# A change to a kernel

A Trainium2 kernel in Tile for eight cores. Each change is traced through the code before it is run; then its result is given, and at the end why.

## The reference

~~~python
import numpy as np
import jax
import jax.numpy as jnp
def _softmax(x, axis=-1):
    return jax.nn.softmax(x, axis=axis)
def _gelu(x):
    return jax.nn.gelu(x, approximate=True)
def _silu(x):
    return jax.nn.silu(x)
def _sigmoid(x):
    return jax.nn.sigmoid(x)
def _layernorm(x, axis=-1, eps=1e-05):
    m = jnp.mean(x, axis=axis, keepdims=True)
    v = jnp.var(x, axis=axis, keepdims=True)
    return (x - m) / jnp.sqrt(v + eps)
def _scatter_add(tgt, idx, src, axis=0):
    return tgt.at[idx].add(src)
def _segment_sum(src, seg, n):
    return jax.ops.segment_sum(src, seg, n)
kernel_name = 'mk_cond_seq_d1_seqx_r4_6c8ee7'
def setup_float32(seed: int=0):
    np.random.seed(seed)
    _w = jnp.asarray
    def _rec_inputs():
        import jax
        import jax.numpy as jnp
        _rk = jax.random.key(0)
        x = 1.648e-05 + 1 * jax.random.normal(jax.random.fold_in(_rk, 1), (32, 256, 288), jnp.float32)
        _lenS = 256 - jax.random.randint(jax.random.fold_in(_rk, 7), (32,), 0, max(1, 256 // 4) + 1, jnp.int32)
        _lenS2 = 256 - jax.random.randint(jax.random.fold_in(_rk, 8), (32,), 0, max(1, 256 // 4) + 1, jnp.int32)
        cond_1152 = 0.00914911 + 1.00357 * jax.random.normal(jax.random.fold_in(_rk, 11), (32, 288), jnp.float32)
        return (x, cond_1152)
    x, cond_1152 = _rec_inputs()
    def _L0_cond_setup():
        import jax, jax.numpy as jnp
        import numpy as np
        B, L, C = (8, 256, 288)
        H = 16
        D = C // H
        FF = int(C * 4.0)
        EPS = 1e-06
        def _layernorm(x):
            mu = jnp.mean(x, axis=-1, keepdims=True)
            var = jnp.mean(jnp.square(x - mu), axis=-1, keepdims=True)
            return (x - mu) * jax.lax.rsqrt(var + EPS)
        def _modulate(x, shift, scale):
            return x * (1.0 + scale) + shift
        def _attention(h, W_qkv, b_qkv, W_proj, b_proj):
            b, l, c = h.shape
            qkv = h @ W_qkv + b_qkv
            qkv = qkv.reshape(b, l, 3, H, D)
            q, k, v = (qkv[:, :, 0], qkv[:, :, 1], qkv[:, :, 2])
            scale = D ** (-0.5)
            scores = jnp.einsum('blhd,bmhd->bhlm', q * scale, k)
            attn = jax.nn.softmax(scores, axis=-1)
            o = jnp.einsum('bhlm,bmhd->blhd', attn, v).reshape(b, l, c)
            return o @ W_proj + b_proj
        key = jax.random.key(0)
        ks = jax.random.split(key, 12)
        s = 0.02
        return {'x': jax.random.normal(ks[0], (B, L, C), jnp.float32), 'c': jax.random.normal(ks[1], (B, 1, C), jnp.float32), 'W_qkv': jax.random.normal(ks[2], (C, 3 * C), jnp.float32) * s, 'b_qkv': jnp.zeros((3 * C,), jnp.float32), 'W_proj': jax.random.normal(ks[3], (C, C), jnp.float32) * s, 'b_proj': jnp.zeros((C,), jnp.float32), 'W_fc1': jax.random.normal(ks[4], (C, FF), jnp.float32) * s, 'b_fc1': jnp.zeros((FF,), jnp.float32), 'W_fc2': jax.random.normal(ks[5], (FF, C), jnp.float32) * s, 'b_fc2': jnp.zeros((C,), jnp.float32), 'W_ada': jax.random.normal(ks[6], (C, 6 * C), jnp.float32) * s, 'b_ada': jnp.zeros((6 * C,), jnp.float32)}
    _L0_cond_all = _L0_cond_setup()
    _L0_cond_in = {k: v for k, v in _L0_cond_all.items() if k in ('W_qkv', 'b_qkv', 'W_proj', 'b_proj', 'W_fc1', 'b_fc1', 'W_fc2', 'b_fc2', 'W_ada', 'b_ada')}
    del _L0_cond_all
    return {'x': x, 'cond_1152': cond_1152, 'L0_cond_W_qkv': _L0_cond_in['W_qkv'], 'L0_cond_b_qkv': _L0_cond_in['b_qkv'], 'L0_cond_W_proj': _L0_cond_in['W_proj'], 'L0_cond_b_proj': _L0_cond_in['b_proj'], 'L0_cond_W_fc1': _L0_cond_in['W_fc1'], 'L0_cond_b_fc1': _L0_cond_in['b_fc1'], 'L0_cond_W_fc2': _L0_cond_in['W_fc2'], 'L0_cond_b_fc2': _L0_cond_in['b_fc2'], 'L0_cond_W_ada': _L0_cond_in['W_ada'], 'L0_cond_b_ada': _L0_cond_in['b_ada']}
def reference_float32(x, cond_1152, L0_cond_W_qkv, L0_cond_b_qkv, L0_cond_W_proj, L0_cond_b_proj, L0_cond_W_fc1, L0_cond_b_fc1, L0_cond_W_fc2, L0_cond_b_fc2, L0_cond_W_ada, L0_cond_b_ada):
    import jax
    import jax.numpy as jnp
    def _L0_cond_ref(x, c, W_qkv, b_qkv, W_proj, b_proj, W_fc1, b_fc1, W_fc2, b_fc2, W_ada, b_ada):
        import jax, jax.numpy as jnp
        import numpy as np
        B, L, C = (8, 256, 288)
        H = 16
        D = C // H
        FF = int(C * 4.0)
        EPS = 1e-06
        def _layernorm(x):
            mu = jnp.mean(x, axis=-1, keepdims=True)
            var = jnp.mean(jnp.square(x - mu), axis=-1, keepdims=True)
            return (x - mu) * jax.lax.rsqrt(var + EPS)
        def _modulate(x, shift, scale):
            return x * (1.0 + scale) + shift
        def _attention(h, W_qkv, b_qkv, W_proj, b_proj):
            b, l, c = h.shape
            qkv = h @ W_qkv + b_qkv
            qkv = qkv.reshape(b, l, 3, H, D)
            q, k, v = (qkv[:, :, 0], qkv[:, :, 1], qkv[:, :, 2])
            scale = D ** (-0.5)
            scores = jnp.einsum('blhd,bmhd->bhlm', q * scale, k)
            attn = jax.nn.softmax(scores, axis=-1)
            o = jnp.einsum('bhlm,bmhd->blhd', attn, v).reshape(b, l, c)
            return o @ W_proj + b_proj
        ada = jax.nn.silu(c) @ W_ada + b_ada
        shift_msa, scale_msa, gate_msa, shift_mlp, scale_mlp, gate_mlp = jnp.split(ada, 6, axis=-1)
        h = _modulate(_layernorm(x), shift_msa, scale_msa)
        x = x + gate_msa * _attention(h, W_qkv, b_qkv, W_proj, b_proj)
        h = _modulate(_layernorm(x), shift_mlp, scale_mlp)
        mlp = jax.nn.gelu(h @ W_fc1 + b_fc1, approximate=True) @ W_fc2 + b_fc2
        x = x + gate_mlp * mlp
        return x
    x = _L0_cond_ref(x, cond_1152[:, None, :], L0_cond_W_qkv, L0_cond_b_qkv, L0_cond_W_proj, L0_cond_b_proj, L0_cond_W_fc1, L0_cond_b_fc1, L0_cond_W_fc2, L0_cond_b_fc2, L0_cond_W_ada, L0_cond_b_ada)
    return x
_drawn_inputs = setup_float32
def setup_float32(seed=0):
    import zlib
    import numpy as np
    out = dict(_drawn_inputs(seed))
    spreads = {'L0_cond_b_qkv': (0.0, 0.8),
     'L0_cond_b_proj': (0.0, 0.36),
     'L0_cond_b_fc1': (0.0, 0.8),
     'L0_cond_b_fc2': (0.0, 0.362),
     'L0_cond_b_ada': (0.0, 0.397)}
    factors = {'L0_cond_W_qkv': 8.0, 'L0_cond_W_proj': 5.523}
    for name, (base, spread) in spreads.items():
        noise = np.random.default_rng([zlib.crc32(name.encode()), seed]).standard_normal(out[name].shape)
        drawn = base * np.exp(spread * noise) if base else spread * noise
        out[name] = jnp.asarray(drawn.astype(out[name].dtype))
    for name, factor in factors.items():
        out[name] = (out[name] * factor).astype(out[name].dtype)
    return out
def setup_inputs():
    return {k: jnp.asarray(v).astype(jnp.bfloat16) for k, v in setup_float32(0).items()}
def reference(**inputs):
    out = reference_float32(**{k: v.astype(jnp.float32) for k, v in inputs.items()})
    return jax.tree.map(lambda v: v.astype(jnp.bfloat16), out)
~~~

## The kernel

This version passes the check below.

~~~python
from concourse import mybir
import concourse.bass as bass
from concourse.libnrt import ArmIdentity
from concourse.kernels.custom_comms.operand import get_peer_info
ET = mybir.EngineType
AF = mybir.ActivationFunctionType
ALU = mybir.AluOpType
BF = mybir.dt.bfloat16
F32 = mybir.dt.float32
NB = 4
C = 288
H = 16
D = 18
FF = 1152
NC_ARMS = 128
SHIFT = 40.0
RC_LO, RC_HI = 1e-30, 1e25
PIECES = [(0, 0, 2), (1, 0, 2), (2, 0, 2), (3, 0, 1), (3, 1, 2)]
def input_shard_spec():
    sh = ("core_a", "core_b", "hbm")
    return {"x": (sh, None, None), "cond_1152": (sh, None)}
def kernel(tc, ins, outs):
    nc = tc.nc
    x, cond = ins["x"], ins["cond_1152"]
    wqkv_d, bqkv_d = ins["L0_cond_W_qkv"], ins["L0_cond_b_qkv"]
    wproj_d, bproj_d = ins["L0_cond_W_proj"], ins["L0_cond_b_proj"]
    wfc1_d, bfc1_d = ins["L0_cond_W_fc1"], ins["L0_cond_b_fc1"]
    wfc2_d, bfc2_d = ins["L0_cond_W_fc2"], ins["L0_cond_b_fc2"]
    wada_d, bada_d = ins["L0_cond_W_ada"], ins["L0_cond_b_ada"]
    out = outs[0]
    by_logical = {a.logical: a for a in (ArmIdentity(k, n=NC_ARMS) for k in range(NC_ARMS))}
    PSUM = bass.MemoryType.PSUM
    with (
        tc.tile_pool(name="const", bufs=1) as cp,
        tc.tile_pool(name="work", bufs=2) as wp,
        tc.tile_pool(name="small", bufs=4) as sp,
        tc.tile_pool(name="dram", bufs=1, space=bass.MemoryType.DRAM) as dp,
        tc.tile_pool(name="sps", bufs=3, space=PSUM) as sps,
        tc.tile_pool(name="wps", bufs=2, space=PSUM) as wps,
    ):
        cin = cp.tile([4, C], BF, name="cin")
        xt = [cp.tile([128, 2, C], BF, name=f"xt{b}") for b in range(NB)]
        wada = cp.tile([97, 3, 6 * C], BF, name="wada")
        wqkv = cp.tile([128, 3, 3 * C], BF, name="wqkv")
        wpad = cp.tile([128, 3, 2, H, 32], BF, name="wpad")
        wproj = cp.tile([97, 3, C], BF, name="wproj")
        wfc1 = cp.tile([128, 3, FF], BF, name="wfc1")
        wfc2 = cp.tile([128, 9, C], BF, name="wfc2")
        qkb = cp.tile([128, 4, 2, 1], BF, name="qkb")
        bvb = cp.tile([128, C], BF, name="bvb")
        bf1b = cp.tile([128, 9], BF, name="bf1b")
        bf1 = cp.tile([128, 9], F32, name="bf1")
        bf2 = cp.tile([128, C], BF, name="bf2")
        warm = cp.tile([128, 512], BF, name="warm")
        ident = cp.tile([128, 128], BF, name="ident")
        mhalf = cp.tile([128, 2, 1], F32, name="mhalf")
        csT = cp.tile([97, 3, 4], BF, name="csT")
        adaT = cp.tile([128, 4, 3, 4], F32, name="adaT")
        grow = cp.tile([4, 2, C], BF, name="grow")
        gdram = dp.tile([4, 2, C], BF, name="gdram")
        gbc = cp.tile([128, NB, 2, C], BF, name="gbc")
        wpj = cp.tile([97, NB, 3, C], BF, name="wpj")
        hT = [cp.tile([128, 3, 256], BF, name=f"hT{b}") for b in range(NB)]
        h2T = [cp.tile([128, 3, 512], BF, name=f"h2T{p}") for p in range(2)]
        oT = [cp.tile([97, 3, 256], BF, name=f"oT{b}") for b in range(NB)]
        vt = [cp.tile([128, 2, H, D + 1], BF, name=f"vt{b}") for b in range(NB)]
        x2 = [cp.tile([128, 2, C], BF, name=f"x2{b}") for b in range(NB)]
        mine = [cp.tile([128, 2, C], BF, name=f"mine{b}") for b in range(NB)]
        rcall = cp.tile([128, NB, 2, H, 1], F32, name="rcall")
        ones = cp.tile([128, 1], F32, name="ones")
        every = [cp.tile([128, 7, j1 - j0, C], BF, name=f"every{b}_{j0}") for b, j0, j1 in PIECES]
        q0, q1 = nc.sync, nc.scalar
        def rows(w, p):
            return w.rearrange("(k p) n -> p k n", p=p)
        def load_split(dst, w):
            q0.dma_start(out=dst[:, 0:2, :], in_=rows(w[0:256, :], 128))
            for i in range(4):
                q0.dma_start(out=dst[32 * i:32 * i + 32, 2, :], in_=w[256:288, :])
        q1.dma_start(out=xt[0][:], in_=x[0].rearrange("(p j) c -> p j c", j=2))
        q0.dma_start(out=cin[:], in_=cond[:, :])
        q0.dma_start(out=wada[0:96, :, 0:2 * C], in_=rows(wada_d, 96)[:, :, 0:2 * C])
        q0.dma_start(out=wada[96:97, 2, :], in_=bada_d[None, :])
        load_split(wqkv, wqkv_d)
        nc.vector.memset(qkb[:], 0.0)
        for h in range(4):
            for s in range(2):
                q1.dma_start(out=qkb[32 * h:32 * h + D, :, s, 0],
                             in_=bqkv_d[s * C:(s + 1) * C].rearrange("(g h d) -> h d g", g=4, h=4)[h])
        for b in range(1, NB):
            q0.dma_start(out=xt[b][:], in_=x[b].rearrange("(p j) c -> p j c", j=2))
        q0.dma_start(out=bvb[:], in_=bqkv_d[2 * C:3 * C].partition_broadcast(128))
        q0.dma_start(out=wada[0:96, :, 2 * C:6 * C], in_=rows(wada_d, 96)[:, :, 2 * C:6 * C])
        q0.dma_start(out=wproj[0:96, :, :], in_=rows(wproj_d, 96))
        q0.dma_start(out=wproj[96:97, 2, :], in_=bproj_d[None, :])
        load_split(wfc1, wfc1_d)
        q0.dma_start(out=bf1b[:], in_=bfc1_d.rearrange("(f p) -> p f", p=128))
        q0.dma_start(out=wfc2[:], in_=rows(wfc2_d, 128))
        q0.dma_start(out=bf2[:], in_=bfc2_d[:].partition_broadcast(128))
        nc.vector.memset(warm[:], 0.0)
        nc.vector.memset(mhalf[:], -0.5)
        nc.vector.memset(ones[:], 1.0)
        nc.vector.memset(csT[96:97, 2, :], 1.0)
        nc.gpsimd.memset(ident[:], 0.0)
        nc.gpsimd.affine_select(
            out=ident[:], in_=ident[:], pattern=[[-1, 128]], compare_op=ALU.not_equal,
            fill=1.0, base=0, channel_multiplier=1,
        )
        def kk(k):
            return 97 if k == 2 else 96
        with (
            tc.collective(replica_groups=[list(range(8))], shared_outs=[e[:] for e in every], sems=len(PIECES)) as cc,
            tc.manual_schedule(engines={ET.PE, ET.Activation, ET.DVE, ET.Pool}),
        ):
            def warmup(n):
                ps = sps.tile([128, 2, 512], F32, name="ss")
                for _ in range(n):
                    nc.tensor.matmul(ps[:, 0], warm[:, 0:128], warm[:], start=True, stop=True)
            def cond_prep():
                th = sp.tile([4, C], F32, name="th")
                nc.scalar.activation(th[:], cin[:], AF.Tanh, scale=0.5)
                nc.vector.tensor_scalar(th[:], th[:], 1.0, 0.5, op0=ALU.add, op1=ALU.mult)
                cs = sp.tile([4, C], BF, name="cs")
                nc.vector.tensor_tensor(cs[:], th[:], cin[:], op=ALU.mult)
                ctp = wps.tile([96, 3, 4], BF, name="wk")
                for k in range(3):
                    nc.tensor.transpose(ctp[:, k, :], cs[:, k * 96:(k + 1) * 96], ident[0:4, 0:4])
                nc.vector.tensor_copy(csT[0:96, :, :], ctp[:])
            def ada_vec(slot, v):
                aps = wps.tile([128, 3, 4], F32, name="wk")
                spans = [(0, 128, 0, 0), (0, 128, 1, 128)] + [(32 * i, 32, 2, 256) for i in range(4)]
                for p0, m, ck, col in spans:
                    for k in range(3):
                        nc.tensor.matmul(
                            aps[p0:p0 + m, ck, :], wada[0:kk(k), k, v * C + col:v * C + col + m],
                            csT[0:kk(k), k, :], start=k == 0, stop=k == 2)
                nc.vector.tensor_scalar(adaT[:, slot], aps[:], 1.0 if slot % 2 else 0.0, None, op0=ALU.add)
            def gates():
                for gi, v in ((0, 2), (1, 5)):
                    ps = wps.tile([4, C], F32, name="wk")
                    for k in range(3):
                        nc.tensor.matmul(ps[:], csT[0:kk(k), k, :], wada[0:kk(k), k, v * C:(v + 1) * C],
                                         start=k == 0, stop=k == 2)
                    nc.vector.tensor_copy(grow[:, gi, :], ps[:])
                nc.sync.dma_start(out=gdram[:], in_=grow[:])
                nc.sync.dma_start(out=gbc[:].rearrange("p b g c -> p (b g c)"),
                                  in_=gdram[:].rearrange("b g c -> (b g c)").partition_broadcast(128))
            def fold_proj(b):
                for k in range(3):
                    nc.gpsimd.tensor_tensor(wpj[0:kk(k), b, k, :], wproj[0:kk(k), k, :],
                                            gbc[0:kk(k), b, 0, :], op=ALU.mult)
            def ln_stats(src, on_dve):
                xn = wp.tile([128, 2, 384], BF, name="xn", bufs=3)
                mv = sp.tile([128, 2, 2], F32, name="mv")
                rs = sp.tile([128, 2, 1], F32, name="rs")
                nm = sp.tile([128, 2, 1], F32, name="nm")
                for j in range(2):
                    st = sp.tile([128, 6], F32, name="st")
                    nc.vector.bn_stats(st[:], src[:, j, :])
                    nc.vector.bn_aggr(mv[:, j], st[:])
                nc.gpsimd.tensor_scalar(rs[:], mv[:, :, 1:2], 1e-6, None, op0=ALU.add)
                nc.gpsimd.tensor_tensor(rs[:], rs[:], mhalf[:], op=ALU.pow)
                if not on_dve:
                    nc.gpsimd.tensor_tensor(nm[:], mv[:, :, 0:1], rs[:], op=ALU.mult)
                    nc.gpsimd.tensor_scalar(nm[:], nm[:], -1.0, None, op0=ALU.mult)
                for j in range(2):
                    for o, i in ((xn[:, j, 0:256], src[:, j, 0:256]),
                                 (xn[:, j, 256:384].rearrange("p (r c) -> p r c", r=4),
                                  src[:, j, None, 256:288].to_broadcast([128, 4, 32]))):
                        if on_dve:
                            nc.vector.tensor_scalar(o, i, mv[:, j, 0:1], rs[:, j], op0=ALU.subtract, op1=ALU.mult)
                        else:
                            nc.gpsimd.tensor_scalar(o, i, rs[:, j], nm[:, j], op0=ALU.mult, op1=ALU.add)
                return xn
            def ln_transpose(xn, dst, b, s_sh, s_sc, ev):
                tp = wps.tile([128, 3, 256], BF, name="wk")
                for k in range(3):
                    for j in range(2):
                        nc.tensor.transpose(tp[:, k, j * 128:(j + 1) * 128], xn[:, j, k * 128:(k + 1) * 128], ident[:])
                for k in range(3):
                    if ev[k] == "a":
                        nc.scalar.activation(dst[:, k], tp[:, k, :], AF.Identity,
                                             bias=adaT[:, s_sh, k, b:b + 1], scale=adaT[:, s_sc, k, b:b + 1])
                    else:
                        nc.vector.tensor_scalar(dst[:, k], tp[:, k, :], adaT[:, s_sc, k, b:b + 1],
                                                adaT[:, s_sh, k, b:b + 1], op0=ALU.mult, op1=ALU.add)
            def h2view(b):
                return h2T[b // 2][:, :, (b % 2) * 256:(b % 2) * 256 + 256]
            def pad_weights():
                for k in range(3):
                    for s in range(2):
                        w = wqkv[:, k, s * C:s * C + 32]
                        win = bass.AP(w.tensor, w.offset, [list(w.ap[0]), [D, H], [1, 32]])
                        nc.vector.tensor_copy(wpad[:, k, s], win)
            def wcols(s, g):
                return slice(4 * g, 4 * g + 4)
            def qk_pair(b, g0, qk):
                pss = [wps.tile([128, 2, 256], F32, name="wk") for _ in range(2)]
                for s in range(2):
                    for i in range(2):
                        g = g0 + i
                        r = 32 * g
                        nc.tensor.matmul(
                            pss[i][:, s, :], wpad[r:r + 32, 2, s, 4 * g:4 * g + 4].rearrange("p h d -> p (h d)"),
                            hT[b][r:r + 32, 2, :], start=True, stop=False)
                    for i in range(2):
                        g = g0 + i
                        for k in range(2):
                            nc.tensor.matmul(
                                pss[i][:, s, :], wpad[:, k, s, 4 * g:4 * g + 4].rearrange("p h d -> p (h d)"),
                                hT[b][:, k, :], start=False, stop=k == 1)
                for i in range(2):
                    g = g0 + i
                    nc.vector.tensor_tensor(qk[:, g], pss[i][:], qkb[:, g].to_broadcast([128, 2, 256]), op=ALU.add)
            def v_proj(b):
                pss = [wps.tile([128, C], F32, name="wk") for _ in range(2)]
                for j in range(2):
                    r = 32 * j
                    nc.tensor.matmul(pss[j][:], hT[b][r:r + 32, 2, j * 128:(j + 1) * 128],
                                     wqkv[r:r + 32, 2, 2 * C:3 * C], start=True, stop=False)
                for j in range(2):
                    for k in range(2):
                        nc.tensor.matmul(pss[j][:], hT[b][:, k, j * 128:(j + 1) * 128],
                                         wqkv[:, k, 2 * C:3 * C], start=False, stop=k == 1)
                    nc.vector.tensor_tensor(
                        vt[b][:, j, :, 0:D], pss[j][:].rearrange("p (h d) -> p h d", h=H),
                        bvb[:].rearrange("p (h d) -> p h d", h=H), op=ALU.add)
            def score_group(qk, pt, g):
                sss = [sps.tile([128, 2, 2, 256], F32, name="ss") for _ in range(2)]
                for kt in range(2):
                    for i in range(4):
                        r = 32 * i
                        nc.tensor.matmul(
                            sss[i // 2][:, i % 2, kt, :], qk[r:r + D, g, 1, kt * 128:(kt + 1) * 128],
                            qk[r:r + D, g, 0, :], start=True, stop=True)
                for i in range(2):
                    h0 = 4 * g + 2 * i
                    nc.scalar.activation(pt[:, h0:h0 + 2], sss[i][:], AF.Exp, bias=-SHIFT, scale=D ** -0.5)
            def pv(b, j, pt, osb):
                ops = wps.tile([128, H, D + 1], F32, name="wk")
                for h in range(H):
                    for kt in range(2):
                        nc.tensor.matmul(
                            ops[:, h, :], pt[:, h, kt, j * 128:(j + 1) * 128], vt[b][:, kt, h, :],
                            start=kt == 0, stop=kt == 1)
                rc = rcall[:, b, j]
                nc.vector.reciprocal(rc, ops[:, :, D:D + 1])
                nc.vector.tensor_tensor(
                    osb[:, j, :].rearrange("p (h d) -> p h d", h=H), ops[:, :, 0:D],
                    rc.to_broadcast([128, H, D]), op=ALU.mult)
            def o_transpose(b, osb):
                tp = wps.tile([96, 3, 256], BF, name="wk")
                for k in range(3):
                    for j in range(2):
                        nc.tensor.transpose(tp[:, k, j * 128:(j + 1) * 128], osb[:, j, k * 96:(k + 1) * 96], ident[:])
                nc.vector.tensor_copy(oT[b][0:96, :, :], tp[:])
            def proj(b):
                for j in range(2):
                    ps = wps.tile([128, C], F32, name="wk")
                    for k in range(3):
                        nc.tensor.matmul(
                            ps[:], oT[b][0:kk(k), k, j * 128:(j + 1) * 128],
                            wpj[0:kk(k), b, k, :], start=k == 0, stop=k == 2)
                    nc.vector.tensor_tensor(x2[b][:, j, :], ps[:], xt[b][:, j, :], op=ALU.add)
            def unsafe_count():
                lim = sp.tile([128, NB * 2 * H], F32, name="lim")
                cnt = sp.tile([128, 1], F32, name="cnt")
                rcf = rcall[:].rearrange("p b j h o -> p (b j h o)")
                nc.vector.tensor_scalar(lim[:], rcf, RC_LO, RC_HI, op0=ALU.max, op1=ALU.min)
                nc.vector.scalar_tensor_tensor(lim[:], lim[:], 1.0, rcf, op0=ALU.mult, op1=ALU.not_equal,
                                               accum_out=cnt[:])
                ps = wps.tile([1, 1], F32, name="wk")
                nc.tensor.matmul(ps[:], cnt[:], ones[:], start=True, stop=True)
                flag = sp.tile([1, 1], mybir.dt.int32, name="flag")
                nc.vector.tensor_copy(flag[:], ps[:])
                return nc.values_load(flag[0:1, 0:1], min_val=0, max_val=NB * 2 * H * 128,
                                      skip_runtime_bounds_check_because="a count of tile elements")
            def exact_batch(b):
                qk = wp.tile([128, 4, 2, 256], BF, name="qk")
                qk_pair(b, 0, qk)
                qk_pair(b, 2, qk)
                pt = wp.tile([128, H, 2, 256], BF, name="pt")
                for h in range(H):
                    r, g = 32 * (h % 4), h // 4
                    for j in range(2):
                        ps = wps.tile([128, 256], F32, name="wk")
                        nc.tensor.matmul(ps[:], qk[r:r + D, g, 0, j * 128:(j + 1) * 128], qk[r:r + D, g, 1, :],
                                         start=True, stop=True)
                        mx = sp.tile([128, 1], F32, name="mx")
                        nc.vector.tensor_reduce(mx[:], ps[:], axis=mybir.AxisListType.X, op=ALU.max)
                        nc.vector.tensor_scalar(mx[:], mx[:], -(D ** -0.5), None, op0=ALU.mult)
                        pr = wp.tile([128, 256], BF, name="pr")
                        nc.scalar.activation(pr[:], ps[:], AF.Exp, bias=mx[:], scale=D ** -0.5)
                        tp = wps.tile([128, 2, 128], BF, name="wk")
                        for kt in range(2):
                            nc.tensor.transpose(tp[:, kt, :], pr[:, kt * 128:(kt + 1) * 128], ident[:])
                        nc.vector.tensor_copy(pt[:, h, :, j * 128:(j + 1) * 128], tp[:])
                ob = wp.tile([128, 2, C], BF, name="osb")
                pv(b, 0, pt, ob)
                pv(b, 1, pt, ob)
                o_transpose(b, ob)
                proj(b)
                ln_transpose(ln_stats(x2[b], True), h2view(b), b, 2, 3, "ddd")
            def fc1_quad(p, f0, n, gl):
                pss = [sps.tile([128, 2, 512], F32, name="ss") for _ in range((n + 1) // 2)]
                for f in range(f0, f0 + n):
                    i = f - f0
                    for k in range(2):
                        nc.tensor.matmul(pss[i // 2][:, i % 2], wfc1[:, k, f * 128:(f + 1) * 128], h2T[p][:, k, :],
                                         start=k == 0, stop=False)
                for f in range(f0, f0 + n):
                    i = f - f0
                    r = 32 * i
                    nc.tensor.matmul(pss[i // 2][:, i % 2], wfc1[r:r + 32, 2, f * 128:(f + 1) * 128],
                                     h2T[p][r:r + 32, 2, :], start=False, stop=True)
                for f in range(f0, f0 + n):
                    i = f - f0
                    nc.scalar.activation(gl[:, f, :], pss[i // 2][:, i % 2], AF.Gelu_apprx_tanh, bias=bf1[:, f:f + 1])
            def fc2_tile(b, j, gl):
                t0 = (b % 2) * 256 + j * 128
                ps = wps.tile([128, C], F32, name="wk")
                for f in range(9):
                    nc.tensor.matmul(ps[:], gl[:, f, t0:t0 + 128], wfc2[:, f, :], start=f == 0, stop=f == 8)
                tmp = wp.tile([128, C], BF, name="tmp")
                nc.vector.tensor_tensor(tmp[:], ps[:], bf2[:], op=ALU.add)
                tm2 = wp.tile([128, C], BF, name="tm2")
                nc.vector.tensor_tensor(tm2[:], tmp[:], gbc[:, b, 1, :], op=ALU.mult)
                nc.vector.tensor_tensor(mine[b][:, j, :], tm2[:], x2[b][:, j, :], op=ALU.add)
            def exchange(i):
                b, j0, j1 = PIECES[i]
                orows = out.rearrange("(r b) (p j) c -> b p r j c", b=NB, j=2)[b][:, :, j0:j1]
                mv_ = mine[b][:, j0:j1]
                for arm in tc.SwitchCoreId([ET.Pool, ET.SP], n=NC_ARMS):
                    rank = arm.logical % 8
                    base = arm.logical - rank
                    if rank:
                        info = get_peer_info(arm.pa, by_logical[base].pa)
                        cc.remote_dma(
                            every[i][:, rank - 1], mv_,
                            remote_sem=cc.sems[i], pid=info.peer_pid, routing_id=info.peer_routing_id,
                            dma_engine_mask=info.peer_dma_mask)
                    else:
                        total = sum(
                            bin(get_peer_info(by_logical[base + r].pa, arm.pa).peer_dma_mask).count("1")
                            for r in range(1, 8))
                        nc.sync.dma_start(out=orows[:, 0], in_=mv_)
                        if i == 0:
                            cc.wait_entry_barrier(synchronizes=[e[:] for e in every])
                        cc.wait_inc(cc.sems[i], total, acquire=[every[i][:]])
                        nc.sync.dma_start(out=orows[:, 1:8], in_=every[i][:])
            warmup(8)
            xns = [None] * NB
            xns[0] = ln_stats(xt[0], True)
            cond_prep()
            ada_vec(1, 1)
            ada_vec(0, 0)
            ln_transpose(xns[0], hT[0], 0, 0, 1, "ada")
            for b in range(NB):
                nc.gpsimd.memset(vt[b][:, :, :, D:D + 1], 1.0)
            pad_weights()
            qks = [wp.tile([128, 4, 2, 256], BF, name="qk")]
            qk_pair(0, 0, qks[0])
            xns[1] = ln_stats(xt[1], False)
            pts, osb = [], None
            for b in range(NB):
                pt = wp.tile([128, H, 2, 256], BF, name="pt")
                pts.append(pt)
                qk = qks[b]
                if b + 1 < NB:
                    qks.append(wp.tile([128, 4, 2, 256], BF, name="qk"))
                for g in range(4):
                    score_group(qk, pt, g)
                    if g == 0:
                        if b == 0:
                            qk_pair(0, 2, qk)
                            ln_transpose(xns[1], hT[1], 1, 0, 1, "ddd")
                        v_proj(b)
                        if b:
                            osb = wp.tile([128, 2, C], BF, name="osb")
                            pv(b - 1, 0, pts[b - 1], osb)
                            if b + 2 < NB:
                                xns[b + 2] = ln_stats(xt[b + 2], False)
                        else:
                            xns[2] = ln_stats(xt[2], False)
                    elif g == 1:
                        if b:
                            pv(b - 1, 1, pts[b - 1], osb)
                            if b + 2 < NB:
                                ln_transpose(xns[b + 2], hT[b + 2], b + 2, 0, 1, "ddd")
                            if b == 3:
                                xns[0] = ln_stats(x2[0], False)
                                xns[1] = ln_stats(x2[1], False)
                        else:
                            gates()
                            ada_vec(3, 4)
                            ada_vec(2, 3)
                            nc.gpsimd.memset(oT[0][96:97, 2, :], 1.0)
                            nc.gpsimd.memset(oT[1][96:97, 2, :], 1.0)
                            nc.gpsimd.memset(oT[2][96:97, 2, :], 1.0)
                            nc.gpsimd.memset(oT[3][96:97, 2, :], 1.0)
                            nc.vector.tensor_copy(bf1[:], bf1b[:])
                    elif g == 2:
                        if b + 1 < NB:
                            qk_pair(b + 1, 0, qks[b + 1])
                        if b:
                            o_transpose(b - 1, osb)
                        else:
                            ln_transpose(xns[2], hT[2], 2, 0, 1, "ddd")
                            fold_proj(0)
                            fold_proj(1)
                        if b == 3:
                            ln_transpose(xns[0], h2view(0), 0, 2, 3, "ddd")
                    elif g == 3:
                        if b:
                            proj(b - 1)
                        if b + 1 < NB:
                            qk_pair(b + 1, 2, qks[b + 1])
                        if b == 1:
                            fold_proj(2)
                            fold_proj(3)
                        if b == 3:
                            ln_transpose(xns[1], h2view(1), 1, 2, 3, "ddd")
            gls = [wp.tile([128, 9, 512], BF, name="gl") for _ in range(2)]
            osb = wp.tile([128, 2, C], BF, name="osb")
            xns[2] = ln_stats(x2[2], False)
            fc1_quad(0, 0, 4, gls[0])
            pv(3, 0, pts[3], osb)
            pv(3, 1, pts[3], osb)
            fc1_quad(0, 4, 4, gls[0])
            o_transpose(3, osb)
            ln_transpose(xns[2], h2view(2), 2, 2, 3, "ddd")
            fc1_quad(0, 8, 1, gls[0])
            proj(3)
            xns[3] = ln_stats(x2[3], True)
            ln_transpose(xns[3], h2view(3), 3, 2, 3, "ddd")
            with tc.If(unsafe_count() > 0):
                for b in range(NB):
                    exact_batch(b)
                fc1_quad(0, 0, 4, gls[0])
                fc1_quad(0, 4, 4, gls[0])
                fc1_quad(0, 8, 1, gls[0])
            for b in range(2):
                for j in range(2):
                    fc2_tile(b, j, gls[0])
                exchange(b)
            fc1_quad(1, 0, 4, gls[1])
            fc1_quad(1, 4, 4, gls[1])
            fc1_quad(1, 8, 1, gls[1])
            fc2_tile(2, 0, gls[1])
            fc2_tile(2, 1, gls[1])
            exchange(2)
            fc2_tile(3, 0, gls[1])
            exchange(3)
            fc2_tile(3, 1, gls[1])
            exchange(4)
~~~

## The check

Each version is built for the chip and then run in the instruction-level simulator with its race detector on. The run must end, and the outputs must be finite and agree with the reference within bounds. A version can fail by a data race, a semaphore race, a deadlock, NaN or inf, wrong values, a read of memory that it has not written, or a refusal by the build. The simulator fills memory that was never written with NaN and refuses most reads of bytes that still belong to an earlier tile. Tile gives a tile its slot at its first write; tiles of one tag take their slots in the order in which the code first writes them, while other ready work may be reordered; a deadlock over slots is found when the kernel is built. The race detector takes semaphore waits and drains, with what follows from them, as order. Queue order serves between TensorE's matmuls and transposes, except in the row-tile case below; on another engine it does not order a compute instruction's write after an earlier compute instruction's read, whatever the distance. It also counts as data races, when nothing orders them, two engines on one PSUM bank and 32-partition quadrant, reads included; two matmuls from different row tiles of one tiling mode into one bank and quadrant; and two Pool instructions in which different Q7 cores both read or both write the same 16 partitions, the cores being counted from each operand's start partition. A wait on an engine's compute instruction covers its earlier compute instructions. Most reads of SBUF or PSUM bytes last written under another tensor's name are refused, padding included.

## Change 1, to the kernel above

~~~diff
--- before.py
+++ after.py
@@ -13,7 +13,7 @@
 D = 18
 FF = 1152
 NC_ARMS = 128
-SHIFT = 40.0
+SHIFT = 85.0
 RC_LO, RC_HI = 1e-30, 1e25
 PIECES = [(0, 0, 2), (1, 0, 2), (2, 0, 2), (3, 0, 1), (3, 1, 2)]
 def input_shard_spec():
~~~

### Trace

1. There is one hunk, `SHIFT = 40.0` to `SHIFT = 85.0`. Its only use is in `score_group`: `AF.Exp, bias=-SHIFT, scale=D ** -0.5`, which writes `pt`. No shape, tag, bank, semaphore or DMA changes. `RC_LO, RC_HI = 1e-30, 1e25` stay as they were.

2. Operand legality. The bias is still a float constant, -85.0 in place of -40.0, and the output is still bf16 `pt` read from PSUM "ss". ScalarE computes `func(scale * in + bias)` in fp32. Nothing new arises for the build.

3. What does the shift do to the numbers? Softmax is invariant to it while nothing under- or overflows. `pv` sums the `D:D + 1` column, giving S = exp(lse - 85), and `nc.vector.reciprocal` gives exp(85 - lse). The guard passes a row while rc <= 1e25 = exp(57.6), so lse >= 27.4. At 40 the bound was lse >= -17.6. The upper side, rc >= 1e-30 = exp(-69.1), now allows lse up to about 154.

4. Sizes of the scores. `W_qkv` has std 0.02 * 8 = 0.16. The modulated input has mean square near 1.4 (ada bias 0.397 plus about 0.2 from the product). q and k then have std about sqrt(288 * 1.4) * 0.16 = 3.2, or 3.3 with the 0.8 bias. The scaled score has std near 3.3 * 3.3 = 11. The maximum over 256 keys is about 27 to 30, spread by several units per row. Many of the 16384 rows per core therefore fall under 27.4, and every core should count some.

5. So the guard fires: `unsafe_count()` clips `rcall` to [1e-30, 1e25] and counts `not_equal`. An infinite rc clips to 1e25, differs from inf, and is counted. The ones matmul adds 128 partition counts; the limit 16384 matches `NB * 2 * H * 128`. The passing version probably skips the `tc.If` body; this one enters it. The body must be traced as live code.

6. `exact_batch` arithmetic. `ps` takes q as stationary and k as moving, so rows are queries and the free axis is keys. `mx` becomes -scale * max, and `Exp` yields at most 1. Two transposes give [keys, queries] per `kt`, copied to `pt[:, h, :, j * 128:(j + 1) * 128]`, the layout that `pv` reads. S is at least about 1, so rc is ordinary. First trip h=0: r=0, g=0; middle h=7: r=96, g=1; last h=15: r=96, g=3. All 16 heads and both j are written.

7. Do later consumers see only recomputed data? For b = 0..3 the body rewrites `osb`, `oT[b][0:96]`, both j of `x2[b]`, and `h2view(b)` across k = 0..2. Row 96 of `oT` keeps its ones. `gls[0]` had been computed from the old `h2T[0]`; the three `fc1_quad(0, ...)` calls inside the body rewrite f = 0..8. `gls[1]`, every `fc2_tile` and every `exchange` come after the If. No stale buffer remains.

8. Hazards in the body. "wk" has two slots; `ps` and `tp` alternate, so a slot's next `ps`, possibly from another row tile, follows the DVE and ACT readers of the last one through the slot release. The reduce on DVE and `Exp` on ACT both read `ps`'s bank; Exp needs `mx`, which comes after the reduce, so they do not overlap. In `fc1_quad` the rows 32*i go to different banks (512 fp32 each), and `qk_pair` uses two tiles. Could cores diverge into a deadlock? The body holds no collective, so differing branches only delay a peer.

9. Can the fast path produce non-finite values first? exp(m - 85) leaves the normal range at m < -2.3, and rc overflows at S < 2.9e-39, lse < -3.7. A row averaging 27 with a spread of 6 to 7 would need to fall more than four spreads. Over 131072 rows that is unlikely though not excluded. Such a row would give 0 * inf in `osb` and a NaN in `x2`, which step 7 shows overwritten before `fc2_tile`. The output would stay clean; only a strict check on intermediates could object.

10. Weighing: no order or space changes, and the accuracy of flagged cores comes from a max-subtracted softmax. The riskiest access is the newly executed exact path; the line that closes the numerics is `with tc.If(unsafe_count() > 0):` with its rewrite of `x2`, `h2T` and `gls[0]`. The residue is a transient inf from an extreme row. The forecast is a pass.

Verdict before the run: it passes the check (chance of passing: 76 in 100).

### Result

The version passed the check.

## Why change 1 passed

A near version produced NaN or inf:

~~~text
concourse.bass_interp.WorkerFailure: Worker process crashed during simulation: 1 (exit code 1), 2 (exit code 1), 3 (exit code 1), 4 (exit code 1), 5 (exit code 1), 6 (exit code 1), 7 (exit code 1), 8 (exit code 1)
Worker 1 raised bass_rust.NonfiniteError: rcall_158 has 36864 nonfinite elements, 100%
(The other workers' errors are in this exception's `raised`, and on stderr.)
~~~

From that version to this one:

~~~diff
--- before.py
+++ after.py
@@ -14,5 +14,5 @@
 FF = 1152
 NC_ARMS = 128
-SHIFT = 400.0
+SHIFT = 85.0
 RC_LO, RC_HI = 1e-30, 1e25
 PIECES = [(0, 0, 2), (1, 0, 2), (2, 0, 2), (3, 0, 1), (3, 1, 2)]
~~~

`SHIFT` cancels in the softmax as long as the sum S and its reciprocal stay representable. The weak place is `nc.vector.reciprocal(rc, ops[:, :, D:D + 1])`, where S = exp(lse - SHIFT).

At 85 the reciprocal overflows only for lse below about -3.7. The trace's estimate puts row maxima near 27 to 30. A row with lse between about -3.7 and 27.4 gives a finite rc above `RC_HI`, so `unsafe_count()` counts it. The `tc.If` body then rewrites `x2` and `h2T` through `exact_batch`, and `gls[0]` through `fc1_quad(0, ...)`, before any `fc2_tile`. That many rows take this path is likely, but no printed count shows it.

At 400 every exponential very likely rounds to zero, so S is 0 and rc is inf. The message counts 36864 = 128 * 16 * 18 elements. That is not the 16384 of all `rcall`, but matches the view `rc.to_broadcast([128, H, D])`, so the stop is likely at the multiply in `pv`, before the guard is reached. The rule comes from the message: here the simulator stops on nonfinite values in an intermediate that `pv` reads back, so the recovery branch cannot excuse them. The line that keeps this version right is `SHIFT = 85.0`.

On a chip. No chip run of this version is shown, and a pass in the simulator leaves that open.

The trace in hindsight. The forecast was right. It rests on steps 3 and 9, which give the bounds lse >= 27.4 for the guard and lse above about -3.7 for a finite reciprocal. Steps 5 and 7 cover the rows that the guard flags: it counts finite but large rc, and the rewrite inside the `tc.If` is complete. Recounted: 85 - 57.6 = 27.4, 128 * 4 * 2 * 16 = 16384 rows per core, and 131072 over eight cores.

Step 4 rests on an estimate of the score spread. Step 9 left open whether "a strict check on intermediates could object"; the near version shows that one does, at least when 100% of the view is nonfinite. Whether a single inf row would be refused is not run. The pass does not show how many rows were flagged, or that the branch was taken.

To carry over. When a constant softmax shift changes, compute the lse at which the sum underflows and its reciprocal overflows, separately from the guard's threshold; a fallback branch does not help if the simulator stops on the intermediate inf first.
